# A change to a kernel

A Trainium2 kernel in raw Bass. Each change is traced through the code before it is run; then its result is given, and at the end why.

## The inputs

From the reference program:

~~~python
kernel_name = 'mk_vit_tower_cls_d1_tok_img768_r4_64a31e'
~~~

The reference program's inputs, by name, type and shape:

~~~text
x: float32 [4, 3, 512, 192]
cls_tok: float32 [1, 1, 192]
L0_tok_freq_bands: float32 [6]
L0_tok_W: float32 [192, 6912]
L0_attn_Wq: float32 [192, 64]
L0_attn_Wk: float32 [192, 64]
L0_attn_Wv: float32 [192, 192]
L0_attn_Wf: float32 [192, 64]
L0_attn_bf: float32 [64]
L0_attn_Wo: float32 [192, 192]
L0_attn_gamma: float32 [192]
L0_attn_beta: float32 [192]
L0_ffn_router_w: float32 [192, 8]
L0_ffn_w_gate: float32 [8, 192, 192]
L0_ffn_w_up: float32 [8, 192, 192]
L0_ffn_w_down: float32 [8, 192, 192]
L0_ffn_ws_gate: float32 [192, 768]
L0_ffn_ws_up: float32 [192, 768]
L0_ffn_ws_down: float32 [768, 192]
L0_ffn_sg_w: float32 [192, 1]
L0_ffn_sg_b: float32 [1]
~~~

## The kernel

This version passes the check below. Parts that the changes do not touch are left out, as marked.

~~~python
from contextlib import ExitStack
import numpy as np
import concourse.bass as bass
from concourse import mybir
F32 = mybir.dt.float32
F32R = mybir.dt.float32r
BF16 = mybir.dt.bfloat16
I32 = mybir.dt.int32
ALU = mybir.AluOpType
ACT = mybir.ActivationFunctionType
AX_X = mybir.AxisListType.X
P = 128
# ... lines 13 to 16 left out
DB = D - P
NF = 6
M = 64
NE = 8
HS = 768
NCS = HS // P
NT = T // P
J = C3 * D
JC = J // P
NG = 2 * JC + 1
SLOTS = 3
CLS = 2
NR = NE + 2
NTOK = B * T + CLS
NBLK = B * NT + 1
NQ = B * NCS
NQB = 19
NTILE = (2 * NTOK - NE) // P + NE
XD = D + DB
ROW = XD + 2
C_DEST, C_GATE = XD, XD + 1
GROUPS = (1, 2, 4, 5, 5, 5, 7, 5, 5)
NXS = 22
NYR = 4
EL = 4
EP = 8
SP_ = 2
LNS = 14
TOPS = 12
GSTEPS = 3
FX = 16
PSTEPS = 20
RSQRT_SEED = float(0x5F3759DF)
TWO_PI = float(np.float32(2.0 * np.pi))
HALF_PI = float(np.float32(0.5 * np.pi))
LN_EPS = 1e-5
DEN_EPS = 1e-6
MAX_ODDS = float(np.float32(1e6) - np.float32(1.0))
CLIP = 20.0
FAR = 1e30
TOK = ((0, 1), (2, 3))
DN0, RT, A0, A1, A2 = 3, 4, 5, 6, 7
XT, GU, HT, YB = (5, 6), (0, 2), 7, 1
CLS_UP = (5, 6, 7)
# ... lines 61 to 68 stand in the diff
                     ("rank", NE), ("o_a", D), ("o_b", D), ("dest", 2 * NBLK), ("iota", NTILE)):
    PACK[name_] = (sum(n for _, n in PACK.values()), cols_)
PACKED = sum(n for _, n in PACK.values())
def build(nc, xT, wT, lead, cls_tok, packed, wsa, wsb, wds, wea, web, wdea, wdeb, blank, slots, ydram, out):
    with ExitStack() as ctx:
        def sb(name, shape, dt=F32):
            return ctx.enter_context(nc.sbuf_tensor(name, shape, dt))
        def sem(name):
            return ctx.enter_context(nc.semaphore(name))
        with ExitStack() as first:
            w_tok = first.enter_context(nc.sbuf_tensor("w_tok", [P, NG, 2 * 3, D], F32))
            feat = first.enter_context(nc.sbuf_tensor("feat", [P, SLOTS, 6, T], F32))
            fx = first.enter_context(nc.sbuf_tensor("fx", [P, FX + (JC + 1) * T], F32))
        f_col = fx[:, 0:NF + 3]
        x = fx[:, FX:FX + (JC + 1) * T].rearrange("p (k t) -> p k t", t=T)
        e_hi, e_lo, e_b = (sb(n, [P, NE, 2 * D], F32R) for n in ("e_hi", "e_lo", "e_b"))
        sr = sb("sr", [P, 2, D])
        yr = sb("yr", [P, NYR, D])
        with ExitStack() as second:
            raw_a = second.enter_context(nc.sbuf_tensor("raw_a", [P, NE, 2 * D], F32))
            raw_b = second.enter_context(nc.sbuf_tensor("raw_b", [P, NE, 2 * D], F32))
        with ExitStack() as third:
            xs = third.enter_context(nc.sbuf_tensor("xs", [P, NXS, ROW], F32))
            wd_ea = third.enter_context(nc.sbuf_tensor("wd_ea", [P, NE, D], F32))
            wd_eb = third.enter_context(nc.sbuf_tensor("wd_eb", [P, NE, D], F32))
        yin = sb("yin", [P, 2, B, NT, D])
        pad = sb("pad", [P, SLOTS * 6 * T - 2 * B * NT * D + FX])
        s_ring = sb("s_ring", [P, 2, T])
        hid_ring = sb("hid_ring", [P, 3, T])
        pack = sb("pack", [P, PACKED])
        def part(name, lo=0, hi=P):
            c0, n = PACK[name]
            return pack[lo:hi, c0:c0 + n]
        wqk_a, wff_a, wv_a, wo_a, gb_a = (part(n) for n in ("qk_a", "ff_a", "v_a", "o_a", "gb_a"))
        wqk_b, wff_b, wv_b, wo_b = (part(n) for n in ("qk_b", "ff_b", "v_b", "o_b"))
        gb_b, neg_bf, sgb = part("gb_b", 0, DB), part("neg_bf"), part("sgb")
        ident, causal = part("ident"), part("causal")
        rank = part("rank")
        iota = part("iota", 0, 1)
        dest = part("dest").bitcast(I32).rearrange("p (c n) -> p c n", c=2)
# ... lines 109 to 112 left out
        one = sb("one", [P, 1])
# ... lines 114 to 124 left out
        with nc.sbuf_tensor("r", [P, 7, T], F32) as r:
# ... lines 126 to 136 left out
        with ExitStack() as fifth:
            fifth.enter_context(nc.sbuf_tensor("pad_x", [P, 4 * T], F32))
# ... lines 139 to 144 left out
        state = sb("state", [P, D + 1])
        s_c = sb("s_c", [P, 1])
        st, mv = sb("st", [P, NT, 6]), sb("mv", [P, NT, 2])
        ve, y, ya = sb("ve", [P, NT]), sb("y", [P, NT]), sb("ya", [P, NT])
        den, rden = sb("den", [P, NT]), sb("rden", [P, NT])
        lg, lg2 = sb("lg", [P, NT, NE + 1]), sb("lg2", [P, NT, NE])
        top = sb("top", [P, 4, NT])
        key = sb("key", [P, NT, NE])
        oh1, oh2 = sb("oh1", [P, NT + 1, NE]), sb("oh2", [P, NT + 1, NE])
        oh12 = sb("oh12", [P, NT + 1, NE], BF16)
        dz, ez, iz = sb("dz", [P, NT, 2]), sb("ez", [P, NT, 2]), sb("iz", [P, NT, 2])
        om, p2 = sb("om", [P, NT]), sb("p2", [P, NT])
        alpha = sb("alpha", [P, NBLK])
        rks = sb("rks", [P, NT + 2, NE])
        cnt, nbk, dold, nxt = sb("cnt", [P, NE]), sb("nbk", [P, NE]), sb("dold", [P, NE]), sb("nxt", [P, 1])
        aft, nba, new = sb("aft", [P, NE]), sb("nba", [P, NE]), sb("new", [P, NE])
        nbi = sb("nbi", [P, NE], I32)
        incl, excl, gap, dd = sb("incl", [P, NE]), sb("excl", [P, NE]), sb("gap", [P, NE]), sb("dd", [P, NE])
        th, base, grow = sb("th", [P, NE]), sb("base", [P, NE]), sb("grow", [P, NE])
        slot, past = sb("slot", [P, NT + 1, NE]), sb("past", [P, NT + 1, NE])
        sl1, sl2 = sb("sl1", [P, NT + 1, NE]), sb("sl2", [P, NT + 1, NE])
        posf = sb("posf", [P, NT + 1, 2])
        posi = sb("posi", [P, 2, NT + 1, 2], I32)
        em_z, em_r, em_w = sb("em_z", [1, NTILE, NE - 1]), sb("em_r", [1, NTILE]), sb("em_w", [1, NTILE])
        emap, emapi = sb("emap", [1, NTILE]), sb("emapi", [1, NTILE], I32)
        ps = ctx.enter_context(nc.psum_tensor("ps", [P, 8, 512], F32))
        R_E, R_PHI, R_S, R_P, R_C, R_QK, R_K = range(7)
        k_rows = r[:, 0, P:NT * P].rearrange("p (j m) -> p j m", m=P)
        states = spare[:, 2:4, :].rearrange("p i t -> p (i t)")[:, 0:(NT - 1) * (D + 1)].rearrange(
            "p (j d) -> p j d", d=D + 1)
        def at_of(a):
            return r[:, R_E:R_E + 1, 2 * P:3 * P] if a == 0 else r[:, 0:4, 0:P]
        def xt_b(a):
            return r[:, R_P, :] if a == 0 else spare[:, 0, :]
        names = """w_small ws_in wds_in wde_in cls_in blank_in split_hi split_done router_split consts_ok zeroed
            n_first r_first sin_first cos_first wt_first n_ready r_raw r_ready sin_ready tok_group
            h_ready ln_step xn_ready xpose1 xta_ready xtb_ready qk_psum f_psum v01_psum v23_psum v_ready
            e_ready ee_ready odds_ready oddsc_ready s_ready scan_ready c_ready p_ready phi_ready
            qk_ready k_in at_psum at_diag kt_psum kt_ready state_psum state_step state_ready av_psum den_ready rden_ready hh_ready hn_ready
            xpose2 nta_ready ntb_ready wo_psum h2_ready xn2_ready xpose3 xh_ready xl_ready
# ... lines 185 to 191 stand in the diff
        S = {n: sem(n) for n in names.split()}
        (w_small, ws_in, wds_in, wde_in, cls_in, blank_in, split_hi, split_done, router_split, consts_ok, zeroed,
         n_first, r_first, sin_first, cos_first, wt_first, n_ready, r_raw, r_ready, sin_ready, tok_group,
         h_ready, ln_step, xn_ready, xpose1, xta_ready, xtb_ready, qk_psum, f_psum, v01_psum, v23_psum, v_ready,
         e_ready, ee_ready, odds_ready, oddsc_ready, s_ready, scan_ready, c_ready, p_ready, phi_ready,
         qk_ready, k_in, at_psum, at_diag, kt_psum, kt_ready, state_psum, state_step, state_ready, av_psum, den_ready, rden_ready, hh_ready, hn_ready,
         xpose2, nta_ready, ntb_ready, wo_psum, h2_ready, xn2_ready, xpose3, xh_ready, xl_ready,
# ... lines 199 to 205 stand in the diff
        wt_in = [sem(f"wt_in{k}") for k in range(NG)]
        xc_in = [sem(f"xc_in{k}") for k in range(JC + 1)]
        xs_in = [sem(f"xs_in{g}") for g in range(len(GROUPS))]
        yscat = [sem(f"yscat{i}") for i in range(NYR)]
        y_in = [sem(f"y_in{b}") for b in range(B)]
        def width(a):
            cls = a == 0
            return (CLS, CLS, 1) if cls else (T, P, NT)
        def residual(a):
            return h_c[:, :, :] if a == 0 else H[:, a - 1, :, :]
        def normed(a):
            return xn_c if a == 0 else xn
        def payload(a, copy=0):
            t = pay_b if copy else pay_a[1 if a == 0 else a % 2]
            return t[0:CLS, NT:NT + 1, :] if a == 0 else t[:, 0:NT, :]
        def operands(a):
            if a == 0:
                return [xc[:, i, :] for i in range(4)]
            return [(X01, X23)[(a - 1) // 2][:, (a - 1) % 2, i, :] for i in range(4)]
        def choice(a):
            TP = width(a)[1]
            lo, hi = (NT, NT + 1) if a == 0 else (0, NT)
            return oh1[0:TP, lo:hi, :], oh2[0:TP, lo:hi, :]
        def alphas(a):
            TP = width(a)[1]
            return alpha[0:TP, NBLK - 1:NBLK] if a == 0 else alpha[0:TP, (a - 1) * NT:a * NT]
        def ranked(a):
            return NT + 1 if a == 1 else NT
        def scattered(a):
            return 16 * 2 * (a * NT + 1)
        def rank_place(a):
            return (RT, P) if a <= 2 else (A2, 0)
        def logit_bank(a):
            return A0 if a == B else RT
        def score_place(j):
            return ps[:, A2, j * P:(j + 1) * P]
        def gain_place(j):
            return ps[:, (A1, A1, A0)[j], (j % 2) * (D + 1):(j % 2 + 1) * (D + 1)]
        def state_at(i):
# ... lines 245 to 260 left out
        def _(sp):
            def load_x(b, k):
                sem_ = xc_in[k]
                if k < JC:
                    sp.dma_start(x[:, k, :], xT[b, k * P:(k + 1) * P, :]).then_inc(sem_, 16)
                else:
                    for half in range(2):
                        sp.dma_start(x[half * DB:(half + 1) * DB, k, :], xT[b, JC * P:J, :]).then_inc(sem_, 16)
            def load_wt(k):
                if k < 2 * JC:
                    j0 = (k // 2) * P
                    src = wT[j0:j0 + P, :, :].rearrange("j (c q i) o -> j c q (i o)", c=2, q=2)[:, :, k % 2, :]
                    sp.dma_start(w_tok[:, k, :, :].rearrange("p (c i) o -> p c (i o)", c=2), src).then_inc(wt_in[k], 16)
                else:
                    for half in range(2):
                        src = wT[JC * P:J, :, :].rearrange("j (c f) o -> j c f o", f=2)[:, :, half, :]
                        sp.dma_start(w_tok[half * DB:(half + 1) * DB, k, :, :], src).then_inc(wt_in[k], 16)
            sp.dma_start(fx[:, 0:FX + T], lead).then_inc(xc_in[0], 16)
            for c in range(2):
                src = wT[0:P, :, :].rearrange("j (c q i) o -> j c q (i o)", c=2, q=2)[:, c, 0, :]
                sp.dma_start(w_tok[:, 0, 3 * c:3 * c + 3, :].rearrange("p i o -> p (i o)"), src).then_inc(
                    (wt_first, wt_in[0])[c], 16)
            load_wt(1)
            sp.dma_start(pack[:, :], packed).then_inc(w_small, 16)
            for k in range(2, NG):
                if k % 2 == 0:
                    load_x(0, x_block(k))
                load_wt(k)
            sp.dma_start(raw_sa[:, :], wsa).then_inc(ws_in, 16)
            sp.dma_start(raw_sb[:, :], wsb).then_inc(ws_in, 16)
            def next_x(a):
                for k in range(JC + 1):
                    sp.wait_ge(r_ready, NG * a + min(2 * k + 2, NG))
                    load_x(a + 1, k)
            next_x(0)
            sp.dma_start(slots, blank).then_inc(blank_in, 16)
            sp.dma_start(w_down[:, :, :].rearrange("p c d -> p (c d)"), wds).then_inc(wds_in, 16)
            next_x(1)
            next_x(2)
            sp.wait_ge(tok_group, NG * B)
            for p in range(EL):
                cut = slice(p * NE // EL, (p + 1) * NE // EL)
# ... lines 303 to 309 stand in the diff
            s = 0
            for g, n in enumerate(GROUPS):
                if s >= NXS:
                    last = s + n - 1 - NXS
                    for i in range(NYR):
                        sp.wait_ge(yscat[i], 16 * (last // NYR + 1))
                sp.dma_start(xs[:, s % NXS:s % NXS + n, :],
                             slots[s * P:(s + n) * P, :].rearrange("(s p) c -> p s c", p=P)).then_inc(xs_in[g], 16)
                s += n
            for i in range(NYR):
                sp.wait_ge(yscat[i], 16 * len(range(i, NTILE, NYR)))
            for b in range(B):
                for c in range(2):
                    lo = c * NTOK + b * T
                    sp.dma_start(yin[:, c, b, :, :],
                                 ydram[lo:lo + T, :].rearrange("(i p) d -> p i d", p=P)).then_inc(y_in[b], 16)
            for c in range(2):
                lo = c * NTOK + B * T
                sp.dma_start(y_cls[:, c, :], ydram[lo:lo + CLS, :]).then_inc(yc_in, 16)
            def store(b):
                sp.wait_ge(final_ready, b + 1)
                sp.dma_start(out[b, 1:T + 1, :].rearrange("(i p) d -> p i d", p=P), H[:, b, :, :]).then_inc(out_dma, 16)
            for b in range(B - 1):
                store(b)
            for half, ready in enumerate((last_half, final_ready)):
                sp.wait_ge(ready, (1, B)[half])
                t0 = half * NT // 2
                sp.dma_start(out[B - 1, 1 + t0 * P:1 + (t0 + NT // 2) * P, :].rearrange("(i p) d -> p i d", p=P),
                             H[:, B - 1, t0:t0 + NT // 2, :]).then_inc(out_dma, 16)
            sp.wait_ge(out_dma, 16 * (B + 1))
            sp.wait_ge(clsout_dma, 16 * B)
        @block.gpsimd
        def _(pool):
            def rounds(a, k):
                q = NG * a + k
                if not (q < SLOTS):
                    pool.wait_ge(tok_group, q - SLOTS + 1)
                pool.wait_ge(xc_in[x_block(k)], x_parts(k) * (a + 1))
                for i in range(3):
                    fi = f_index(k, i)
                    ins = pool.tensor_scalar(feat[:, k % SLOTS, i, :].bitcast(I32), x[:, x_block(k), :],
                                             f_col[:, fi:fi + 1], 1.0, ALU.mult, ALU.mult)
                    if q == 0 and i < 2:
                        ins.then_inc(n_first, 1)
                ins.then_inc(n_ready, 1)
            def second_payload(a):
                pool.wait_ge(xn2_ready, a + 1)
                if a >= 2:
                    pool.wait_ge(scat, scattered(a - 1))
                for a_ in ((0, 1) if a == 1 else (a,)):
                    TP, nt = width(a_)[1:]
                    b0 = NBLK - 1 if a_ == 0 else (a_ - 1) * NT
                    one_, two_ = payload(a_), payload(a_, 1)
                    pool.tensor_copy(two_[:, :, 0:XD], one_[:, :, 0:XD])
                    for c, p_ in enumerate((one_, two_)):
                        ins = pool.tensor_copy(p_[:, :, C_DEST].bitcast(I32), dest[0:TP, c, b0:b0 + nt])
                ins.then_inc(payb_ready, 1)
            def scatter(a, t):
                if t == 0:
                    pool.wait_ge(blank_in, 16)
                    pool.wait_ge(payb_ready, a)
                    pool.wait_ge(gates_ready, a + 1)
                    pool.wait_ge(slots_ready, a)
                TP = CLS if t == NT else P
                for c in range(2):
                    idx = posi[0:TP, a % 2, t, c:c + 1]
                    pool.indirect_dma_start(slots, bass.IndirectOffsetOnAxis(ap=idx, axis=0),
                                            (pay_a[a % 2], pay_b)[c][0:TP, t, :], None).then_inc(scat, 16)
            def y_scatter(s):
                pool.wait_ge(ry_ready, s + 1)
                idx = xs[:, s % NXS, C_DEST:C_DEST + 1].bitcast(I32)
                pool.indirect_dma_start(ydram, bass.IndirectOffsetOnAxis(ap=idx, axis=0),
                                        yr[:, s % NYR, :], None).then_inc(yscat[s % NYR], 16)
            for b in range(B):
                for k in range(NG):
                    rounds(b, k)
                    if b >= 2:
                        if k == 1:
                            second_payload(b - 1)
# ... lines 389 to 397 stand in the diff
            for s in range(NTILE):
                y_scatter(s)
        @block.scalar
        def _(act):
            def sines(a, k, halves=(0, 1)):
                q = NG * a + k
                if q == 0:
                    for i in range(3):
                        act.wait_ge(r_raw, i + 1)
                        ins = act.activation(feat[:, 0, i, :], feat[:, 0, 3 + i, :], ACT.Sin, scale=TWO_PI)
                        ins.then_inc((sin_first, sin_ready)[i // 2], 1)
                    for lo, hi, folded, done in ((3, 4, r_first, cos_first), (4, 6, r_ready, sin_ready)):
                        act.wait_ge(folded, 1)
                        act.activation(feat[:, 0, lo:hi, :], feat[:, 0, lo:hi, :], ACT.Sin, bias=half_pi[:, :],
                                       scale=-TWO_PI).then_inc(done, 1)
                    halves = ()
                if 0 in halves:
                    act.wait_ge(r_ready, q + 1)
                    act.activation(feat[:, k % SLOTS, 0:3, :], feat[:, k % SLOTS, 0:3, :], ACT.Sin,
                                   scale=TWO_PI).then_inc(sin_ready, 1)
                if 1 in halves:
                    act.activation(feat[:, k % SLOTS, 3:6, :], feat[:, k % SLOTS, 3:6, :], ACT.Sin,
                                   bias=half_pi[:, :], scale=-TWO_PI).then_inc(sin_ready, 1)
            def take_h(b):
                act.wait_ge(tok_group, NG * (b + 1))
                if b == 0:
                    act.wait_ge(split_done, SP_)
                for i in range(2):
                    ins = act.activation(H[:, b, 2 * i:2 * i + 2, :].rearrange("p a b -> p (a b)"),
                                         ps[:, TOK[b % 2][i], 0:2 * D], ACT.Copy)
                ins.then_inc(h_ready, 1)
            def attn1(a):
                W, TP, nt = width(a)
                act.wait_ge(xpose1, a + 1)
                act.activation(xt_a[:, 0:W], ps[:, A0, 0:W], ACT.Copy).then_inc(xta_ready, 1)
            def take_v(a, i):
                W, TP, nt = width(a)
                if i == 0:
                    act.wait_ge(v01_psum, a + 1)
                else:
# ... lines 438 to 502 left out
            def split_hi_piece(p):
                act.wait_ge(ws_in, 32)
                n = NCS * 2 * P // SP_
                cut, cols = slice(p * NCS // SP_, (p + 1) * NCS // SP_), slice(p * n, (p + 1) * n)
                act.activation(wa_hi[:, cut, :, :].rearrange("p c t n -> p (c t n)"), raw_sa[:, cols], ACT.Copy)
                act.activation(wb[:, cut, :, :].rearrange("p c t n -> p (c t n)"), raw_sb[:, cols],
                               ACT.Copy).then_inc(split_hi, 1)
            def expert_hi(p):
                act.wait_ge(eraw_in, 32 * EL)
                cut = slice(p * NE // EP, (p + 1) * NE // EP)
                act.activation(e_hi[:, cut, :].rearrange("p e n -> p (e n)"),
                               raw_a[:, cut, :].rearrange("p e n -> p (e n)"), ACT.Copy)
                act.activation(e_b[:, cut, :].rearrange("p e n -> p (e n)"),
                               raw_b[:, cut, :].rearrange("p e n -> p (e n)"), ACT.Copy).then_inc(esplit_hi, 1)
            def tile_high(s):
                act.wait_ge(rxt_psum, s + 1)
                if s >= 2:
                    act.wait_ge(rgu_psum, s - 1)
                act.activation(xhr[:, s % 2, :], ps[:, XT[s % 2], 0:2 * P], ACT.Copy).then_inc(rxh_ready, 1)
            def tile_silu(s):
                act.wait_ge(rgu_psum, s + 1)
                if s >= 2:
                    act.wait_ge(rhid_ready, s - 1)
                act.activation(sr[:, s % 2, :], ps[:, GU[s % 2], 0:D], ACT.Silu).then_inc(rsilu_ready, 1)
# ... lines 527 to 583 left out
            for q in range(NQB):
# ... lines 585 to 608 left out
                for p in range(EP):
                    if Q_HI[p] == q:
# ... lines 611 to 627 left out
        def _(dve):
            def layernorm(src, dst, a, which, TP, nt, done, twice=False, parts=(0, 1, 2)):
# ... lines 630 to 651 left out
                if 2 in parts:
                    for i in range(nt):
                        ins = dve.tensor_scalar(dst[0:TP, i, 0:D], src[0:TP, i, 0:D], mv[0:TP, i, 0:1],
                                                y[0:TP, i:i + 1], ALU.subtract, ALU.mult)
                        if twice:
                            ins = dve.tensor_scalar(dst[0:TP, i, D:XD], src[0:TP, i, P:D], mv[0:TP, i, 0:1],
                                                    y[0:TP, i:i + 1], ALU.subtract, ALU.mult)
                    ins.then_inc(done, 1)
            def remainders(a, k):
# ... lines 661 to 663 left out
                for i in range(3):
                    fi = f_index(k, i)
                    ins = dve.scalar_tensor_tensor(feat[:, s, i, :], x[:, x_block(k), :], f_col[:, fi:fi + 1],
                                                   feat[:, s, i, :].bitcast(I32), ALU.mult, ALU.subtract)
# ... lines 668 to 671 left out
            def first_remainders():
                for i in range(3):
                    dve.wait_ge((n_first, n_ready)[i // 2], (i + 1, 1)[i // 2])
                    dve.scalar_tensor_tensor(feat[:, 0, 3 + i, :], x[:, 0, :], f_col[:, i:i + 1],
                                             feat[:, 0, i, :].bitcast(I32), ALU.mult, ALU.subtract).then_inc(r_raw, 1)
# ... lines 677 to 688 left out
            def attn1(a):
                W, TP, nt = width(a)
                dve.wait_ge(xpose1, a + 1)
                dve.tensor_copy(xt_b(a)[DB:P, 0:W], ps[0:DB, A1, 0:W]).then_inc(xtb_ready, 1)
# ... lines 693 to 766 left out
            def attn6(a):
                W, TP, nt = width(a)
                dve.wait_ge(xpose2, a + 1)
                dve.tensor_scalar(xt_b(a)[DB:P, 0:W], ps[0:DB, A2, 0:W], gb_b[:, 0:1], gb_b[:, 1:2], ALU.mult,
# ... lines 771 to 788 left out
            def attn8(a):
# ... lines 790 to 792 left out
                dve.tensor_tensor(xl_a_, ps[:, A2, 0:W], xh_a_.bitcast(F32), ALU.subtract)
                dve.tensor_tensor(xl_b_, ps[:, A1, 0:W], xh_b_.bitcast(F32), ALU.subtract).then_inc(xl_ready, 1)
            def router(a):
# ... lines 796 to 821 left out
                dve.tensor_tensor(dz[0:TP, 0:nt, 0], top[0:TP, 2, 0:nt], top[0:TP, 0, 0:nt], ALU.subtract)
# ... lines 823 to 844 left out
            def places(a, parts=(0, 1, 2)):
# ... lines 846 to 854 left out
                if 0 in parts:
# ... lines 856 to 860 left out
                    next_(dve.tensor_tensor(new[:, :], nba[:, :], nbk[:, :], ALU.subtract))
                    next_(dve.tensor_tensor_scan(incl[:, :], one[:, 0:1].to_broadcast([P, NE]), new[:, :],
                                                 nxt[:, 0:1], ALU.mult, ALU.add))
                    next_(dve.tensor_tensor(excl[:, :], incl[:, :], new[:, :], ALU.subtract))
                    dve.scalar_tensor_tensor(th[:, :], nbk[:, :], float(P), cnt[:, :], ALU.mult, ALU.subtract)
                    dve.scalar_tensor_tensor(base[:, :], cnt[:, :], -1.0, dold[:, :], ALU.add, ALU.add)
                    next_(dve.tensor_tensor(gap[:, :], excl[:, :], nbk[:, :], ALU.subtract))
                    next_(dve.scalar_tensor_tensor(dd[:, :], gap[:, :], float(P), dold[:, :], ALU.mult, ALU.subtract))
# ... lines 869 to 878 left out
                        dve.wait_ge(scat, scattered(a - 2))
                    ins = dve.tensor_copy(posi[:, a % 2, 0:n, :], posf[:, 0:n, :])
                    ins.then_inc(slots_ready, 1)
                    next_(dve.tensor_copy(cnt[:, :], aft[:, :]))
                if 2 in parts:
                    wide_t = iota.unsqueeze(2).to_broadcast([1, NTILE, NE - 1])
                    firsts = excl[0:1, 1:NE].unsqueeze(1).to_broadcast([1, NTILE, NE - 1])
                    dve.tensor_copy(nbk[:, :], nba[:, :])
                    dve.tensor_copy(nxt[:, :], incl[:, NE - 1:NE])
                    dve.tensor_scalar(em_w[:, :], iota, incl[0:1, NE - 1:NE], -float(NE - 1), ALU.is_ge, ALU.mult)
                    dve.tensor_tensor(em_z[:, :, :], wide_t, firsts, ALU.is_ge)
                    next_(dve.scalar_tensor_tensor(grow[:, :], new[:, :], 0.0, dd[:, :], ALU.is_gt, ALU.mult))
                    next_(dve.tensor_tensor(dold[:, :], dold[:, :], grow[:, :], ALU.add))
                    next_(dve.tensor_reduce(em_r[:, :], em_z[:, :, :], AX_X, ALU.add))
                    next_(dve.tensor_tensor(emap[:, :], emap[:, :], em_w[:, :], ALU.add))
                    next_(dve.tensor_tensor(emap[:, :], emap[:, :], em_r[:, :], ALU.add))
                    if a == B:
                        dve.tensor_copy(emapi[:, :], emap[:, :]).then_inc(emap_ready, 1)
            def hidden(q):
                dve.wait_ge(u_psum, q + 1)
                dve.wait_ge(silu_ready, q + 1)
                if q >= 3:
                    dve.wait_ge(down_ready, q - 2)
                dve.tensor_tensor(hid_ring[:, q % 3, :], s_ring[:, q % 2, :], ps[:, shared_bank(q, 1), :],
                                  ALU.mult).then_inc(hid_ready, 1)
            def finish(f):
                dve.wait_ge(down_ready, NCS * (f + 1))
                for t in range(NT):
                    h_ = H[:, f, t, :]
                    ins = dve.scalar_tensor_tensor(h_, ps[:, DN0 + t // 2, (t % 2) * D:(t % 2 + 1) * D],
                                                   alpha[:, f * NT + t:f * NT + t + 1], h_, ALU.mult, ALU.add)
                ins.then_inc(out_ready, 1)
            def split_piece(p):
                n = NCS * 2 * P // SP_
                cut, cols = slice(p * NCS // SP_, (p + 1) * NCS // SP_), slice(p * n, (p + 1) * n)
                dve.wait_ge(split_hi, p + 1)
                dve.tensor_tensor(wa_lo[:, cut, :, :].rearrange("p c t n -> p (c t n)"), raw_sa[:, cols],
                                  wa_hi[:, cut, :, :].rearrange("p c t n -> p (c t n)").bitcast(F32), ALU.subtract)
                low = wb[DB:P, cut, :, :].rearrange("p c t n -> p (c t n)")
                dve.tensor_tensor(low, raw_sb[DB:P, cols], low.bitcast(F32), ALU.subtract).then_inc(split_done, 1)
            def expert_lo(p):
                cut = slice(p * NE // EP, (p + 1) * NE // EP)
                dve.wait_ge(esplit_hi, p + 1)
                dve.tensor_tensor(e_lo[:, cut, :].rearrange("p e n -> p (e n)"),
                                  raw_a[:, cut, :].rearrange("p e n -> p (e n)"),
                                  e_hi[:, cut, :].rearrange("p e n -> p (e n)").bitcast(F32), ALU.subtract)
                low = e_b[DB:P, cut, :].rearrange("p e n -> p (e n)")
                dve.tensor_tensor(low, raw_b[DB:P, cut, :].rearrange("p e n -> p (e n)"), low.bitcast(F32),
                                  ALU.subtract).then_inc(esplit_done, 1)
            def tile_low(s):
                dve.wait_ge(rxh_ready, s + 1)
                if s >= 2:
                    dve.wait_ge(rgu_psum, s - 1)
                dve.tensor_tensor(xlr[:, s % 2, :], ps[:, XT[s % 2], 0:2 * P], xhr[:, s % 2, :].bitcast(F32),
                                  ALU.subtract).then_inc(rxl_ready, 1)
            def tile_hidden(s):
                dve.wait_ge(rsilu_ready, s + 1)
                if s >= 2:
                    dve.wait_ge(rht_psum, s - 1)
                dve.tensor_tensor(hidt[:, s % 2, 0:D], sr[:, s % 2, :], ps[:, GU[s % 2], D:2 * D],
                                  ALU.mult).then_inc(rhid_ready, 1)
            def tile_out(s):
                dve.wait_ge(rdn_psum, s + 1)
                if s >= NYR:
                    dve.wait_ge(yscat[s % NYR], 16 * (s // NYR))
                dve.tensor_scalar(yr[:, s % NYR, :], ps[:, YB, 0:D], xs[:, s % NXS, C_GATE:C_GATE + 1], None,
                                  ALU.mult).then_inc(ry_ready, 1)
            def cls_hidden(n):
                dve.wait_ge(siluc_ready, n + 1)
                u = ps[0:CLS, CLS_UP[n], :].rearrange("p (j h m) -> p j h m", j=2, h=2)
                dve.tensor_tensor(hid_cls[:, n, :, :], s_cls[:, n, :, :], u[:, :, 1, :], ALU.mult).then_inc(hidc_ready, 1)
            def cls_hidden_t():
                dve.wait_ge(htc_psum, 1)
                dve.tensor_copy(ht_cls[:, :], ps[:, CLS_UP[0], 0:NCS * CLS]).then_inc(htc_ready, 1)
            def cls_shared():
                dve.wait_ge(downc_ready, 1)
                dve.scalar_tensor_tensor(h_c[:, 0, :], ps[0:CLS, CLS_UP[1], 0:D], alphas(0)[:, 0:1], h_c[:, 0, :],
                                         ALU.mult, ALU.add).then_inc(sharedc_ready, 1)
                dve.wait_ge(sharedc_ready, 1)
            def flat(t):
                return t.rearrange("p i d -> p (i d)")
            def combine(b):
                dve.wait_ge(y_in[b], 32)
                if b < B - 1:
                    dve.wait_ge(out_ready, b + 1)
                h_ = flat(H[:, b, :, :])
                dve.tensor_tensor(h_, h_, flat(yin[:, 0, b, :, :]), ALU.add).then_inc(done_step, 1)
                dve.wait_ge(done_step, b + 1)
                ins = dve.tensor_tensor(h_, h_, flat(yin[:, 1, b, :, :]), ALU.add)
# ... lines 968 to 1011 left out
            dve.tensor_tensor(wra_lo[:, :], wr_raw[:, 0, :], wra_hi[:, :].bitcast(F32), ALU.subtract)
            dve.tensor_tensor(wrb[DB:P, :], wr_raw[DB:P, 1, :], wrb[DB:P, :].bitcast(F32),
                              ALU.subtract).then_inc(router_split, 1)
# ... lines 1015 to 1029 left out
            dve.memset(spare[0:DB, 0, :], 0.0)
# ... lines 1031 to 1066 left out
                    remainders(b + 1, 0)
                attn8(b)
            attn0(B)
            for q in range(NQB):
                if q == Q_X1:
                    attn1(B)
                if q == Q_QKV:
                    router(B - 1)
                if q == Q_V23:
                    running_sum(B)
                    weigh_qk(B)
                if q == Q_LN2:
                    divide(B)
                    norm_heads(B)
                if q == Q_X2:
                    attn6(B)
                if q == Q_LN3:
                    attn7(B)
                if q == Q_LG:
                    attn8(B)
                if q == Q_RK:
                    router(B)
                    gates(B)
                    places(B, [0])
                if q in (NCS + 2, 2 * NCS + 2):
                    finish(q // NCS - 1)
                hidden(q)
                if q == Q_QKV:
                    gates(B - 1)
                    negatives(B)
                    clip_odds(B)
                if q == Q_V23:
                    places(B - 1, [0])
                if q == Q_SCORES:
                    attn3(B)
                    add_states(B)
                    places(B - 1, [1])
                    places(B - 1, [2])
                if q == Q_RK:
# ... lines 1106 to 1112 stand in the diff
            for i in range(NTILE + 3):
                if i < NTILE:
                    tile_low(i)
                if i == 0:
                    finish(2)
                if 1 <= i < NTILE + 1:
                    tile_hidden(i - 1)
                if i >= 3:
                    tile_out(i - 3)
            hidden(NQB)
            for n in range(3):
                cls_hidden(n)
            hidden(NQB + 1)
            cls_hidden_t()
            hidden(NQB + 2)
            combine(0)
            cls_shared()
            combine(1)
            hidden(NQB + 3)
            combine(2)
            cls_combine()
            hidden(NQB + 4)
            combine(3)
            for t in range(NT):
                if t == 0:
                    dve.wait_ge(down_half, 1)
                if t == NT // 2:
                    dve.wait_ge(down_ready, NQ)
                h_ = H[:, B - 1, t, :]
                ins = dve.scalar_tensor_tensor(h_, ps[:, DN0 + t // 2, (t % 2) * D:(t % 2 + 1) * D],
                                               alpha[:, (B - 1) * NT + t:(B - 1) * NT + t + 1], h_, ALU.mult, ALU.add)
                if t == NT // 2 - 1:
                    ins.then_inc(last_half, 1)
            ins.then_inc(final_ready, 1)
        @block.tensor
        def _(pe):
            def project(a, k, recs=range(6)):
                q = NG * a + k
                if q == 0:
# ... lines 1152 to 1173 left out
            def attn1(a):
# ... lines 1175 to 1179 left out
                for i in range(nt):
                    ins = pe.transpose(ps[0:DB, A1, i * P:(i + 1) * P], xn_[:, i, P:D], ident)
# ... lines 1182 to 1206 left out
            def attn3(a):
# ... lines 1208 to 1217 left out
                for j in range(nt):
                    c = slice(j * P, j * P + TP)
# ... lines 1220 to 1244 left out
            def attn6(a):
# ... lines 1246 to 1250 left out
                for i in range(nt):
                    ins = pe.transpose(ps[0:DB, A2, i * P:(i + 1) * P], xn_[:, i, P:D], ident)
# ... lines 1253 to 1275 left out
            def router(a):
# ... lines 1277 to 1282 left out
                for i in range(nt):
                    o, c = ps[0:TP, logit_bank(a), 16 * i:16 * i + NR], slice(i * P, i * P + TP)
# ... lines 1285 to 1313 left out
            def up_one(q, i):
# ... lines 1315 to 1320 left out
                if q in (1, 2) and bank in TOK[1]:
                    pe.wait_ge(h_ready, B)
                if NQB <= q < NQB + 2:
                    if bank == YB:
                        pe.wait_ge(ry_ready, NTILE)
                    else:
                        pe.wait_ge(rhid_ready, NTILE - (NTILE - 1 - GU.index(bank)) % 2)
                xh_a_, xl_a_, xh_b_, xl_b_ = operands(f + 1)
                product(ps[:, bank, :], c, i, xh_a_, xl_a_, xh_b_, xl_b_).then_inc((g_psum, u_psum)[i], 1)
            def up(q):
                up_one(q, 0)
                up_one(q, 1)
            def down(q):
                f, c = q // NCS, q % NCS
                pe.wait_ge(hid_ready, q + 1)
                if q == 0:
                    pe.wait_ge(h_ready, B)
                    pe.wait_ge(dz_ready, B)
                    pe.wait_ge(wds_in, 16)
                if c == 0 and f >= 1:
                    pe.wait_ge(out_ready, f)
                for t in range(NT):
                    ins = pe.matmul(ps[:, DN0 + t // 2, (t % 2) * D:(t % 2 + 1) * D],
                                    hid_ring[:, q % 3, t * P:(t + 1) * P], w_down[:, c, :],
                                    start=(c == 0 and t % 2 == 0), stop=(c == NCS - 1), skip_group_check=True)
                    if q == NQ - 1 and t == NT // 2 - 1:
                        ins.then_inc(down_half, 1)
                ins.then_inc(down_ready, 1)
            def tile_x(s):
                if s == sum(GROUPS[0:group_of(s)]):
                    pe.wait_ge(xs_in[group_of(s)], 16)
                if s >= 2:
                    pe.wait_ge(rxl_ready, s - 1)
                pe.transpose(ps[:, XT[s % 2], 0:P], xs[:, s % NXS, 0:P], ident)
                pe.transpose(ps[:, XT[s % 2], P:2 * P], xs[:, s % NXS, P:XD], ident).then_inc(rxt_psum, 1)
            def tile_up(s, e):
                o = ps[:, GU[s % 2], 0:2 * D]
                def of(w):
                    return w[:, bass.ds(e, 1), :].rearrange("p e n -> p (e n)")
# ... lines 1360 to 1366 stand in the diff
                xh, xl = xhr[:, s % 2, :], xlr[:, s % 2, :]
                pe.matmul(o, xh[:, 0:P], of(e_hi), start=True, stop=False)
                pe.matmul(o, xh[:, 0:P], of(e_lo), start=False, stop=False)
                pe.matmul(o, xl[:, 0:P], of(e_hi), start=False, stop=False)
                pe.matmul(o, xh[:, P:2 * P], of(e_b), start=False, stop=False)
                pe.matmul(o, xl[:, P:2 * P], of(e_b), start=False, stop=True).then_inc(rgu_psum, 1)
            def tile_hidden_t(s):
                pe.wait_ge(rhid_ready, s + 1)
                if s == 0:
                    pe.wait_ge(hidt_zero, 1)
                if s >= 1:
                    pe.wait_ge(rhtr_ready, s)
                pe.transpose(ps[:, HT, 0:P], hidt[:, s % 2, 0:P], ident)
                pe.transpose(ps[:, HT, P:2 * P], hidt[:, s % 2, P:2 * P], ident).then_inc(rht_psum, 1)
            def tile_down(s, e):
                pe.wait_ge(rhtr_ready, s + 1)
                if s >= 1:
                    pe.wait_ge(ry_ready, s)
                if s == 0:
                    pe.wait_ge(wde_in, 32)
                o = ps[:, YB, 0:D]
                pe.matmul(o, htr[:, s % 2, 0:P], wd_ea[:, bass.ds(e, 1), :].rearrange("p e n -> p (e n)"),
                          start=True, stop=False)
                pe.matmul(o, htr[:, s % 2, P:2 * P], wd_eb[:, bass.ds(e, 1), :].rearrange("p e n -> p (e n)"),
                          start=False, stop=True).then_inc(rdn_psum, 1)
            def cls_up():
                pe.wait_ge(rxl_ready, NTILE)
                pe.wait_ge(rhtr_ready, NTILE)
                xh_a_, xl_a_, xh_b_, xl_b_ = operands(0)
                for n in range(3):
                    o = ps[0:CLS, CLS_UP[n], :]
                    def of(w):
                        return w[:, 2 * n:2 * n + 2, :, :].rearrange("p c t n -> p (c t n)")
                    pe.matmul(o, xh_a_, of(wa_hi), start=True, stop=False)
                    pe.matmul(o, xh_a_, of(wa_lo), start=False, stop=False)
                    pe.matmul(o, xl_a_, of(wa_hi), start=False, stop=False)
                    pe.matmul(o, xh_b_, of(wb), start=False, stop=False)
                    pe.matmul(o, xl_b_, of(wb), start=False, stop=True).then_inc(gc_psum, 1)
            def cls_hidden_t():
# ... lines 1406 to 1518 left out
def kernel(x, cls_tok, L0_tok_freq_bands, L0_tok_W, L0_attn_Wq, L0_attn_Wk, L0_attn_Wv, L0_attn_Wf, L0_attn_bf,
# ... lines 1520 to 1532 left out
    for name, w in (("qk", qk), ("ff", ff), ("v", np.asarray(L0_attn_Wv)), ("o", np.asarray(L0_attn_Wo))):
        put(name + "_a", w[0:P])
        put(name + "_b", w[P:D], DB)
# ... lines 1536 to 1557 left out
    wde[:, 0], wde[0:DB, 1] = wd_[0:P], wd_[P:D]
    fr = np.asarray(L0_tok_freq_bands)
    lead = np.zeros((P, FX + T), np.float32)
    for half in range(2):
        lead[half * DB:(half + 1) * DB, 0:NF + 3] = np.concatenate([fr, fr[half::2]])
# ... lines 1563 to 1588 left out
~~~

## The check

Each version is built for the chip and then run in the instruction-level simulator with its race detector on. The run must end, and the outputs must be finite and agree with the reference within bounds. A version can fail by a data race, a semaphore race, a deadlock, NaN or inf, wrong values, a read of memory that it has not written, or a refusal by the build. The simulator fills memory that was never written with NaN and refuses most reads of bytes that still belong to an earlier tile.

## Change 1, to the kernel above

~~~diff
--- before.py
+++ after.py
@@ -61,8 +61,9 @@
 AV_BANK, WO_BANK = (A2, A1), (A1, A0)
 Q_X1, Q_QKV, Q_V23, Q_SCORES, Q_AV, Q_X2, Q_WO, Q_X3, Q_LG, Q_RK = 1, 2, 3, 4, 5, 7, 8, 10, 11, 12
 Q_LN2, Q_LN3 = Q_X2 - 1, Q_X3 - 1
-Q_HI = (4, 4, 4, 7, 7, 9, 10, 10)
-Q_LO = (5, 5, 5, 8, 8, 10, 11, 11)
+Q_HI = (4, 4, 5, 5, 6, 9, 10, 10)
+Q_LO = (None, None, None, None, 7, 10, 11, 11)
+POOL_LO = 4
 PACK = {}
 for name_, cols_ in (("ident", P), ("causal", P), ("qk_a", 2 * M), ("qk_b", 2 * M), ("ff_a", 2 * M), ("ff_b", 2 * M),
                      ("v_a", D), ("v_b", D), ("neg_bf", 1), ("gb_a", 2), ("gb_b", 2), ("wr", 2 * NR), ("sgb", 1),
@@ -185,7 +186,7 @@
             lg_psum top_step dz_ready ez_ready gt_step oh_ready gates_ready rank_psum rk_ready pos_step slots_ready emap_ready
             payb_ready scat
             g_psum u_psum silu_ready hid_ready down_ready down_half out_ready
-            eraw_in esplit_hi esplit_done rxt_psum rxh_ready rxl_ready rgu_psum rsilu_ready rhid_ready
+            eraw_in esplit_hi esplit_done esplit_pool rxt_psum rxh_ready rxl_ready rgu_psum rsilu_ready rhid_ready
             rht_psum rhtr_ready rdn_psum ry_ready hidt_zero
             gc_psum siluc_ready hidc_ready htc_psum htc_ready downc_ready sharedc_ready
             yc_in done_step last_half final_ready finalc_ready out_dma clsout_dma"""
@@ -199,7 +200,7 @@
          lg_psum, top_step, dz_ready, ez_ready, gt_step, oh_ready, gates_ready, rank_psum, rk_ready, pos_step, slots_ready, emap_ready,
          payb_ready, scat,
          g_psum, u_psum, silu_ready, hid_ready, down_ready, down_half, out_ready,
-         eraw_in, esplit_hi, esplit_done, rxt_psum, rxh_ready, rxl_ready, rgu_psum, rsilu_ready, rhid_ready,
+         eraw_in, esplit_hi, esplit_done, esplit_pool, rxt_psum, rxh_ready, rxl_ready, rgu_psum, rsilu_ready, rhid_ready,
          rht_psum, rhtr_ready, rdn_psum, ry_ready, hidt_zero,
          gc_psum, siluc_ready, hidc_ready, htc_psum, htc_ready, downc_ready, sharedc_ready,
          yc_in, done_step, last_half, final_ready, finalc_ready, out_dma, clsout_dma) = (S[n] for n in names.split())
@@ -303,7 +304,8 @@
                 cols = slice(cut.start * 2 * D, cut.stop * 2 * D)
                 sp.dma_start(raw_a[:, cut, :].rearrange("p e n -> p (e n)"), wea[:, cols]).then_inc(eraw_in, 16)
                 sp.dma_start(raw_b[:, cut, :].rearrange("p e n -> p (e n)"), web[:, cols]).then_inc(eraw_in, 16)
-            sp.wait_ge(esplit_done, EP)
+            sp.wait_ge(esplit_done, EP - POOL_LO)
+            sp.wait_ge(esplit_pool, 2 * POOL_LO)
             sp.dma_start(wd_ea[:, :, :].rearrange("p e d -> p (e d)"), wdea).then_inc(wde_in, 16)
             sp.dma_start(wd_eb[:, :, :].rearrange("p e d -> p (e d)"), wdeb).then_inc(wde_in, 16)
             sp.wait_ge(scat, scattered(B))
@@ -389,9 +391,24 @@
                         for t in {6: (0,), 7: (1, 2), 8: (3, 4)}.get(k, ()):
                             if t < ranked(b - 1):
                                 scatter(b - 1, t)
+            def expert_lo(p):
+                cut = slice(p * NE // EP, (p + 1) * NE // EP)
+                pool.wait_ge(esplit_hi, p + 1)
+                if p >= 1:
+                    pool.wait_ge(esplit_pool, 2 * p)
+                pool.tensor_tensor(e_lo[:, cut, :].rearrange("p e n -> p (e n)"),
+                                   raw_a[:, cut, :].rearrange("p e n -> p (e n)"),
+                                   e_hi[:, cut, :].rearrange("p e n -> p (e n)").bitcast(F32),
+                                   ALU.subtract).then_inc(esplit_pool, 1)
+                pool.wait_ge(esplit_pool, 2 * p + 1)
+                low = e_b[DB:P, cut, :].rearrange("p e n -> p (e n)")
+                pool.tensor_tensor(low, raw_b[DB:P, cut, :].rearrange("p e n -> p (e n)"), low.bitcast(F32),
+                                   ALU.subtract).then_inc(esplit_pool, 1)
             second_payload(B - 1)
             for t in range(ranked(B - 1)):
                 scatter(B - 1, t)
+            for p in range(POOL_LO):
+                expert_lo(p)
             second_payload(B)
             for t in range(ranked(B)):
                 scatter(B, t)
@@ -1106,7 +1123,7 @@
                     places(B, [1])
                 if q == Q_RK + 2:
                     places(B, [2])
-                for p in range(EP):
+                for p in range(POOL_LO, EP):
                     if Q_LO[p] == q:
                         expert_lo(p)
             dve.memset(hidt[:, :, D:2 * P], 0.0).then_inc(hidt_zero, 1)
@@ -1360,7 +1377,8 @@
                 pe.wait_ge(rxh_ready, s + 1)
                 pe.wait_ge(rxl_ready, s + 1)
                 if s == 0:
-                    pe.wait_ge(esplit_done, EP)
+                    pe.wait_ge(esplit_done, EP - POOL_LO)
+                    pe.wait_ge(esplit_pool, 2 * POOL_LO)
                     pe.wait_ge(silu_ready, NQB)
                 if s >= 2:
                     pe.wait_ge(rhid_ready, s - 1)
~~~

### Trace

1. The diff, hunk by hunk.
- Hunk 1: `Q_HI` becomes (4,4,5,5,6,9,10,10), `Q_LO` becomes (None ×4, 7,10,11,11), and `POOL_LO = 4` is new. This moves `expert_hi` on ScalarE and `expert_lo` on VectorE within the `q` loop.
- Hunks 2 and 3: a new semaphore `esplit_pool`, in the name list and in the tuple.
- Hunk 4: SP waits `esplit_done >= 4` and `esplit_pool >= 8` before loading `wd_ea`, `wd_eb`.
- Hunk 5: a GpSimd `expert_lo(p)` for p = 0..3, between the scatters of a = 3 and `second_payload(B)`. It reads `raw_a`, `raw_b`, `e_hi`, `e_b` and writes `e_lo` and `e_b[DB:P]`.
- Hunk 6: VectorE runs `expert_lo` for p = 4..7 only.
- Hunk 7: `tile_up(0)` on TensorE waits on both counts.

2. Constants. `EP = 8` and `NE = 8` give one expert per piece, `cut = slice(p, p+1)`. `GROUPS` sums to 39 = `NTILE`. With B = 4 and T = 512, `NTOK` = 2050 and (4100 − 8)//128 + 8 = 31 + 8 = 39, which agrees. `load_x` fills 128 partitions with two halves of `DB`, so `DB` = 64, D = 192, and a piece is 384 elements per partition.

3. Names. `esplit_pool` stands after `esplit_done` in both lists, so the unpacking stays aligned. One more semaphore is small against the 256 on the core, of which some are reserved. `Q_LO[p] == q` now reads indices 4..7 only: 7, 10, 11, 11, all below `NQB = 19`. `expert_lo` is defined inside the GpSimd block before its use.

4. Counts on `esplit_pool`. Piece 0 waits `esplit_hi >= 1`, its first op takes the count to 1, the wait for 1 follows, and the second op gives 2. Piece 1 waits `esplit_hi >= 2` and `esplit_pool >= 2`, then gives 3 and 4. Piece 3 waits `esplit_hi >= 4` and 6, gives 7, waits 7, gives 8. Can two increments be in flight together, so that different ones meet a wait? Each op is issued behind a wait for the previous increment, so every value has one source. The total 8 equals `2 * POOL_LO`. On `esplit_done`, four VectorE pieces give 4 = `EP - POOL_LO`. Both SP and TensorE thresholds are the final values.

5. Ordering of the data. `expert_hi(p)` writes `e_hi` and then `e_b` of expert p, with the increment on the second activation; both engines wait `esplit_hi >= p + 1` before reading. `raw_a` and `raw_b` land before `act.wait_ge(eraw_in, 32 * EL)`, the full 128, and GpSimd inherits that through `esplit_hi`. GpSimd works on experts 0..3 while ScalarE writes expert 4 and later and VectorE works on 4..7: disjoint column ranges. `raw_a`/`raw_b` are released before `xs`, `wd_ea`, `wd_eb` are allocated, so those may share bytes. SP now waits for all eight pieces before the `wd_ea` load, and the `xs` loads follow on the same sequencer. That overwrite is closed by `sp.wait_ge(esplit_pool, 2 * POOL_LO)`. `e_lo` of experts 0..3 is written by GpSimd before TensorE passes the same wait.

6. Do earlier `Q_HI` values touch bytes still in use? The first piece stays at q = 4 and carries the `eraw_in` wait, which follows SP's `tok_group >= NG * B`. Pieces 3 and 4 move from q = 7 to 5 and 6, piece 2 from 4 to 5; all lie behind that same wait on the ScalarE queue. The tensors that `e_hi`, `e_lo`, `e_b` may overlay (`w_tok`, `feat`, `fx`) belong to the phase that `tok_group` ends, and the GpSimd writes sit behind `esplit_hi`.

7. Can the new waits form a cycle? GpSimd reaches the pieces after `second_payload(3)` and `scatter(3, t)`, which need `gates_ready >= 4` and `slots_ready >= 3`. VectorE issues `gates(B - 1)` at q = 2 and `places(B - 1, [1])` at q = `Q_SCORES` = 4. GpSimd then needs `esplit_hi >= 4`, issued by ScalarE at q = 5. VectorE needs `esplit_hi >= 5` after `hidden(7)`, with piece 4 at ScalarE q = 6; piece 5 is 9 against 10, pieces 6 and 7 are 10 against 11. What waits on GpSimd in turn? `dve.wait_ge(scat, scattered(a - 2))` for a = 3 needs the scatters of a = 1, and for a = 4 those of a = 2, both issued before the new block. `second_payload(B)` comes later and needs `xn2_ready >= 5`, from `attn7(B)` at q = 9. SP's `esplit_pool` wait precedes only later loads and the output stores. The body of the ScalarE loop at q = 4..6 is left out, so its own waits cannot be listed. On the printed lines no wait leads from ScalarE q ≤ 5 back to the GpSimd pieces.

8. Neighbours on GpSimd. Before the block are indirect DMAs reading `pay_a`, `pay_b`, `posi`; after it, `second_payload(B)` waits `scat >= scattered(3)` and copies into `pay_b`. None of these names `e_lo` or `e_b`. Within the block the two ops of a piece touch different tensors and are separated by completion waits. The Trainium skill, GPSIMD Engine Reference, warns that consecutive Pool instructions are no barrier between the Q7 cores; `pool.wait_ge(esplit_pool, 2 * p + 1)` and `2 * p` supply that barrier.

9. Legality of the new operands. All operands are in SBUF, so the PSUM ban on GpSimd is not met. The second op has `low`, `raw_b[DB:P]` and the output all starting at partition 64, over 64 partitions; the first starts all three at 0. The Trainium skill, VectorE: DVE Perf Modes, states that the back end refuses a `tensor_tensor` whose SBUF inputs start at different partitions, and here they are equal. The inputs are F32 (`raw_a`, `e_hi...bitcast(F32)`), but the outputs `e_lo` and `low` are declared `F32R`. Is a float32r output allowed from GpSimd? The Trainium skill does not say. The printed GpSimd code of the passing version writes I32 views and payload tiles, never these tensors, so this question stays open.

10. Values. `e_lo = raw_a − e_hi` and the lower half `e_b = raw_b − e_b` are the same subtractions in fp32 on the same slices. Each expert is processed exactly once (0..3 on GpSimd, 4..7 on VectorE), so the in-place op is not applied twice. If GpSimd rounded its float32r output differently, only the small residual term would shift.

11. Weighing. The counts match, each wait has one source, the slices are disjoint and no cycle shows in the printed lines. The riskiest new access is the GpSimd read of `raw_a`/`raw_b` against the later loads of `wd_ea`, `wd_eb` and `xs`, closed by `sp.wait_ge(esplit_pool, 2 * POOL_LO)`. The open risk is a build refusal of the float32r output on GpSimd, which would be met first if it exists; a deadlock through the omitted ScalarE lines ranks well below. No printed line shows either, so the forecast is a pass, with moderate confidence.

Verdict before the run: it passes the check (chance of passing: 66 in 100).

### Result

The version failed with a data race.

~~~text
RaceCondition: Serialization hazard (Pool instruction with Q7 core 4 reading SBUF partitions 64-79 then Pool instruction with Q7 core 0 reading SBUF partitions 64-79): the earlier instruction completes at semaphore $177 >= 416 and engine Pool has only waited for $177 >= 288 when the current instruction issues; two Q7 cores both reading, or both writing, the same 16 SBUF partitions at the same time can corrupt data and hang the Pool engine (seen on trn2 hardware). Make the Pool engine wait for the earlier instruction's completion before it issues the current one.
Earlier instruction:
I-453 :  PL DMACopy out=[dt.float32@slots_set:[[258, 4992], [1, 258]]] in=[dt.float32@pay_b_set+774:[[1290, 128], [1, 258]], dt.int32@posi_set+17:[[20, 128], [1, 1]], R[Pool_last_index_451]] queue=qPoolDynamic mode=Copy oob_is_err=True cce_op=AluOpType.bypass single_packet=False ant_dge_precooked=False  update:S[scat]+=16
Current instruction:
I-457 :  PL TensorTensor wait:S[esplit_pool]>=1 out=[dt.float32r@e_b_set+196608:[[3072, 64], [1, 384]]] in=[dt.float32@raw_b_set+196608:[[3072, 64], [1, 384]], dt.float32@e_b_set+196608:[[3072, 64], [1, 384]]] op=AluOpType.subtract  update:S[esplit_pool]++1
~~~

## Trying a fix

The message names I-453, the `pay_b` scatter of `scatter(3, 3)`, and I-457, the second op of `expert_lo(0)`. `scattered(3)` is 16 * 2 * 13 = 416, while the last wait on `scat`, in `second_payload(3)`, is for `scattered(2)` = 288. Cores count from an operand's start partition: 64-79 belong to core 4 in the scatter and core 0 in the `[DB:P]` op. The new loop after the scatters exposes this; `esplit_pool` orders only its own ops. The repair must complete the scatters before the pieces; one wait before the loop covers all four. The same slip follows the loop: the last `[DB:P]` op can still run when `second_payload(B)` starts copies from partition 0, and its `xn2_ready` and `scat` waits do not count that op. A wait for 2 * 4 = 8 mends it.

~~~diff
--- before.py
+++ after.py
@@ -408,6 +408,8 @@
             for t in range(ranked(B - 1)):
                 scatter(B - 1, t)
+            pool.wait_ge(scat, scattered(B - 1))
             for p in range(POOL_LO):
                 expert_lo(p)
+            pool.wait_ge(esplit_pool, 2 * POOL_LO)
             second_payload(B)
             for t in range(ranked(B)):
~~~

All 26 scatters of a = 1 to 3 raise `scat` to exactly 416 before the first piece, and `esplit_pool` reaches exactly 8 before the next copies, so both changes of core mapping are separated. Both counts come from instructions already issued on GpSimd, so neither wait closes a cycle on its own. The message shows the float32r output was built. What remains is a hidden hazard elsewhere or a wait in the left-out ScalarE lines; a pass is likely. Chance of passing: 88 in 100.

The patched version passed the check.

The pass confirms that the two waits together satisfy the check; the patched version was not run on a chip. It cures the fault with all eight subtractions still on GpSimd. No run was made with the `scat` wait but without the wait for `2 * POOL_LO`, so the need for the latter rests on the code. The `scat` wait could stand just before the first `low` op; placed before the loop, it gives up overlap of the first `e_lo` op with the scatters.

## Why change 1 failed

The deciding rule comes from the message: two Q7 cores must not both read, or both write, the same 16 partitions at once, whichever tensors they name. The message reports corruption and hangs on trn2; no chip run of this kernel is shown.

In the original kernel this subtraction ran on VectorE, and the printed GpSimd compute ops start at partition 0, so they put the same core on the same partitions as the scatters.

The trace in hindsight. Step 8 went wrong. It set the neighbouring instructions aside with "None of these names `e_lo` or `e_b`", assuming that a GpSimd hazard needs a shared tensor. The `esplit_pool` waits that it took for the barrier order the new ops only among themselves, not against the eight scatter DMAs of a = 3 before them or the copies of `second_payload(B)` after them.

Step 9 noted operands "all starting at partition 64" but tested only that the starts are equal. It never asked which core serves an operand starting at 64, although no printed GpSimd compute op of the original slices from `DB`.

The risk named in steps 9 and 11, a refused float32r output, was no fault: the patched version still writes both `e_lo` and `low` from GpSimd. Step 11 also named the wrong riskiest access: it weighed the reads of `raw_a`/`raw_b` against the later loads, which were closed, and not the `low` op against its neighbours on GpSimd. The counts of steps 2 and 4 recount correctly.

To carry over. When an op on a partition slice that starts above 0, such as `[DB:P]`, moves to GpSimd, check that GpSimd has waited for the completion count of, or has passed an explicit drain after, its earlier instructions in which a different core reads, or writes, partitions that the op also reads, or writes, indirect DMAs included, even where the tensors differ. Check in the same way that later GpSimd instructions that put another core on those partitions come behind a wait for the moved op or an explicit drain.
